# Layer zero routing: expert-share computation split into two scheduled work items on the Vector engine

A Trainium2 kernel in raw Bass, reviewed for correctness before it was run.

## The reference

~~~python
import numpy as np
import jax
import jax.numpy as jnp
def _softmax(x, axis=-1):
    return jax.nn.softmax(x, axis=axis)
def _gelu(x):
    return jax.nn.gelu(x, approximate=True)
def _silu(x):
    return jax.nn.silu(x)
def _sigmoid(x):
    return jax.nn.sigmoid(x)
def _layernorm(x, axis=-1, eps=1e-05):
    m = jnp.mean(x, axis=axis, keepdims=True)
    v = jnp.var(x, axis=axis, keepdims=True)
    return (x - m) / jnp.sqrt(v + eps)
def _scatter_add(tgt, idx, src, axis=0):
    return tgt.at[idx].add(src)
def _segment_sum(src, seg, n):
    return jax.ops.segment_sum(src, seg, n)
kernel_name = 'mk_seq_preln_d2_jaxref_r8_8dbafa'
def setup_inputs(seed: int=0):
    np.random.seed(seed)
    _w = jnp.asarray
    def _L0_attn_setup():
        import jax, jax.numpy as jnp
        import numpy as np
        N_EMBD = 128
        N_HEAD = 16
        SEQ = 256
        BATCH = 2
        NEG = -1000000000.0
        key = jax.random.key(seed)
        k0, k1, k2 = jax.random.split(key, 3)
        return {'hidden_states': jax.random.normal(k0, (BATCH, SEQ, N_EMBD), dtype=jnp.float32), 'w_attn': jax.random.normal(k1, (3 * N_EMBD, N_EMBD), dtype=jnp.float32) * 0.02, 'b_attn': jnp.zeros((3 * N_EMBD,), dtype=jnp.float32), 'w_proj': jax.random.normal(k2, (N_EMBD, N_EMBD), dtype=jnp.float32) * 0.02, 'b_proj': jnp.zeros((N_EMBD,), dtype=jnp.float32)}
    _L0_attn_in = _L0_attn_setup()
    def _L0_ffn_setup():
        import jax, jax.numpy as jnp
        import numpy as np
        D_MODEL = 128
        D_FF = 512
        NUM_EXPERTS = 8
        TOP_K = 2
        key = jax.random.key(seed)
        ks = jax.random.split(key, 8)
        s_in = 1.0 / np.sqrt(D_MODEL)
        s_ff = 1.0 / np.sqrt(D_FF)
        x = jax.random.normal(ks[0], (2, 256, D_MODEL), dtype=jnp.float32)
        Wg = jax.random.uniform(ks[1], (D_MODEL, NUM_EXPERTS), minval=-s_in, maxval=s_in, dtype=jnp.float32)
        bg = jax.random.uniform(ks[2], (NUM_EXPERTS,), minval=-s_in, maxval=s_in, dtype=jnp.float32)
        W1 = jax.random.uniform(ks[3], (NUM_EXPERTS, D_MODEL, D_FF), minval=-s_in, maxval=s_in, dtype=jnp.float32)
        b1 = jax.random.uniform(ks[4], (NUM_EXPERTS, D_FF), minval=-s_in, maxval=s_in, dtype=jnp.float32)
        W2 = jax.random.uniform(ks[5], (NUM_EXPERTS, D_FF, D_MODEL), minval=-s_ff, maxval=s_ff, dtype=jnp.float32)
        b2 = jax.random.uniform(ks[6], (NUM_EXPERTS, D_MODEL), minval=-s_ff, maxval=s_ff, dtype=jnp.float32)
        return {'x': x, 'Wg': Wg, 'bg': bg, 'W1': W1, 'b1': b1, 'W2': W2, 'b2': b2}
    _L0_ffn_in = _L0_ffn_setup()
    def _L1_attn_setup():
        import jax, jax.numpy as jnp
        import numpy as np
        B, T, E, H = (2, 256, 128, 16)
        HD = E // H
        def _xavier(key, shape):
            limit = float(np.sqrt(6.0 / (shape[0] + shape[1])))
            return jax.random.uniform(key, shape, dtype=jnp.float32, minval=-limit, maxval=limit)
        key = jax.random.key(seed)
        kx, kq, kk, kv = jax.random.split(key, 4)
        return {'x': jax.random.normal(kx, (B, T, E), dtype=jnp.float32), 'w_Q': _xavier(kq, (E, E)), 'w_K': _xavier(kk, (E, E)), 'w_V': _xavier(kv, (E, E))}
    _L1_attn_in = _L1_attn_setup()
    def _L1_ffn_setup():
        import jax, jax.numpy as jnp
        import numpy as np
        BLOCK = 16
        _GRID = jnp.array([0.0, 0.5, 1.0, 1.5, 2.0, 3.0, 4.0, 6.0], dtype=jnp.float32)
        _MID = jnp.array([0.25, 0.75, 1.25, 1.75, 2.5, 3.5, 5.0], dtype=jnp.float32)
        def fp4_quant_dequant(x):
            shape = x.shape
            xb = x.reshape(shape[:-1] + (shape[-1] // BLOCK, BLOCK))
            scale = jnp.max(jnp.abs(xb), axis=-1, keepdims=True) / 6.0
            scale = jnp.maximum(scale, jnp.float32(1e-12))
            xn = xb / scale
            idx = jnp.searchsorted(_MID, jnp.abs(xn))
            q = _GRID[idx] * jnp.sign(xn) * scale
            return q.reshape(shape)
        def fp4_linear(x, w):
            xq = fp4_quant_dequant(x)
            wq = fp4_quant_dequant(w)
            return jnp.einsum('bsk,nk->bsn', xq, wq)
        key = jax.random.key(seed)
        k1, k2, k3, k4 = jax.random.split(key, 4)
        H, I = (128, 352)
        x = jax.random.normal(k1, (4, 512, H), dtype=jnp.float32)
        w_gate = jax.random.normal(k2, (I, H), dtype=jnp.float32) * 0.02
        w_up = jax.random.normal(k3, (I, H), dtype=jnp.float32) * 0.02
        w_down = jax.random.normal(k4, (H, I), dtype=jnp.float32) * 0.02
        return {'x': x, 'w_gate': w_gate, 'w_up': w_up, 'w_down': w_down}
    _L1_ffn_in = _L1_ffn_setup()
    _d = {'L0_attn_hidden_states': _L0_attn_in['hidden_states'], 'L0_attn_w_attn': _L0_attn_in['w_attn'], 'L0_attn_b_attn': _L0_attn_in['b_attn'], 'L0_attn_w_proj': _L0_attn_in['w_proj'], 'L0_attn_b_proj': _L0_attn_in['b_proj'], 'L0_ffn_Wg': _L0_ffn_in['Wg'], 'L0_ffn_bg': _L0_ffn_in['bg'], 'L0_ffn_W1': _L0_ffn_in['W1'], 'L0_ffn_b1': _L0_ffn_in['b1'], 'L0_ffn_W2': _L0_ffn_in['W2'], 'L0_ffn_b2': _L0_ffn_in['b2'], 'L1_attn_w_Q': _L1_attn_in['w_Q'], 'L1_attn_w_K': _L1_attn_in['w_K'], 'L1_attn_w_V': _L1_attn_in['w_V'], 'L1_ffn_w_gate': _L1_ffn_in['w_gate'], 'L1_ffn_w_up': _L1_ffn_in['w_up'], 'L1_ffn_w_down': _L1_ffn_in['w_down']}
    _x0 = _d['L0_attn_hidden_states']
    _d['L0_attn_hidden_states'] = jax.random.normal(jax.random.fold_in(jax.random.key(seed), 1), (16, 512, 128), dtype=_x0.dtype)
    del _x0
    return _d
def reference(L0_attn_hidden_states, L0_attn_w_attn, L0_attn_b_attn, L0_attn_w_proj, L0_attn_b_proj, L0_ffn_Wg, L0_ffn_bg, L0_ffn_W1, L0_ffn_b1, L0_ffn_W2, L0_ffn_b2, L1_attn_w_Q, L1_attn_w_K, L1_attn_w_V, L1_ffn_w_gate, L1_ffn_w_up, L1_ffn_w_down):
    def _L0_attn_ref(hidden_states, w_attn, b_attn, w_proj, b_proj):
        import jax, jax.numpy as jnp
        import numpy as np
        N_EMBD = 128
        N_HEAD = 16
        SEQ = 256
        BATCH = 2
        NEG = -1000000000.0
        B, S, E = hidden_states.shape
        H = N_HEAD
        D = E // H
        qkv = hidden_states @ w_attn.T + b_attn
        q, k, v = jnp.split(qkv, 3, axis=-1)
        split = lambda t: t.reshape(B, S, H, D).transpose(0, 2, 1, 3)
        q, k, v = (split(q), split(k), split(v))
        w = jnp.einsum('bhnd,bhmd->bhnm', q, k) * jax.lax.rsqrt(float(D))
        mask = jnp.tril(jnp.ones((S, S), dtype=jnp.float32))
        w = jnp.where(mask > 0, w, NEG)
        w = jax.nn.softmax(w, axis=-1)
        attn = jnp.einsum('bhnm,bhmd->bhnd', w, v)
        attn = attn.transpose(0, 2, 1, 3).reshape(B, S, E)
        return attn @ w_proj.T + b_proj
    def _L0_ffn_ref(x, Wg, bg, W1, b1, W2, b2):
        import jax, jax.numpy as jnp
        import numpy as np
        D_MODEL = 128
        D_FF = 512
        NUM_EXPERTS = 8
        TOP_K = 2
        gate_logits = jnp.einsum('bsd,de->bse', x, Wg) + bg
        gate_probs = jax.nn.softmax(gate_logits, axis=-1)
        topk_probs, topk_idx = jax.lax.top_k(gate_probs, TOP_K)
        topk_probs = topk_probs / jnp.sum(topk_probs, axis=-1, keepdims=True)
        onehot = jax.nn.one_hot(topk_idx, NUM_EXPERTS, dtype=x.dtype)
        weights = jnp.einsum('bske,bsk->bse', onehot, topk_probs)
        h = jnp.einsum('bsd,edf->bsef', x, W1) + b1
        h = jax.nn.gelu(h, approximate=False)
        y = jnp.einsum('bsef,efd->bsed', h, W2) + b2
        return jnp.einsum('bsed,bse->bsd', y, weights)
    def _L1_attn_ref(x, w_Q, w_K, w_V):
        import jax, jax.numpy as jnp
        import numpy as np
        B, T, E, H = (2, 256, 128, 16)
        HD = E // H
        def _xavier(key, shape):
            limit = float(np.sqrt(6.0 / (shape[0] + shape[1])))
            return jax.random.uniform(key, shape, dtype=jnp.float32, minval=-limit, maxval=limit)
        Bs, Ts, Es = x.shape
        q = (x @ w_Q).reshape(Bs, Ts, H, HD).transpose(0, 2, 1, 3)
        k = (x @ w_K).reshape(Bs, Ts, H, HD).transpose(0, 2, 1, 3)
        v = (x @ w_V).reshape(Bs, Ts, H, HD).transpose(0, 2, 1, 3)
        scores = jnp.einsum('bhtd,bhsd->bhts', q, k) / jnp.sqrt(jnp.asarray(HD, x.dtype))
        probs = jax.nn.softmax(scores, axis=-1)
        attn = jnp.einsum('bhts,bhsd->bhtd', probs, v)
        return attn.transpose(0, 2, 1, 3).reshape(Bs, Ts, H * HD)
    def _L1_ffn_ref(x, w_gate, w_up, w_down):
        import jax, jax.numpy as jnp
        import numpy as np
        BLOCK = 16
        _GRID = jnp.array([0.0, 0.5, 1.0, 1.5, 2.0, 3.0, 4.0, 6.0], dtype=jnp.float32)
        _MID = jnp.array([0.25, 0.75, 1.25, 1.75, 2.5, 3.5, 5.0], dtype=jnp.float32)
        def fp4_quant_dequant(x):
            shape = x.shape
            xb = x.reshape(shape[:-1] + (shape[-1] // BLOCK, BLOCK))
            scale = jnp.max(jnp.abs(xb), axis=-1, keepdims=True) / 6.0
            scale = jnp.maximum(scale, jnp.float32(1e-12))
            xn = xb / scale
            idx = jnp.searchsorted(_MID, jnp.abs(xn))
            q = _GRID[idx] * jnp.sign(xn) * scale
            return q.reshape(shape)
        def fp4_linear(x, w):
            xq = fp4_quant_dequant(x)
            wq = fp4_quant_dequant(w)
            return jnp.einsum('bsk,nk->bsn', xq, wq)
        gate = fp4_linear(x, w_gate)
        y = fp4_linear(x, w_up)
        h = jax.nn.silu(gate) * y
        return fp4_linear(h, w_down)
    x = L0_attn_hidden_states
    x = x + _L0_attn_ref(_layernorm(x, axis=-1), L0_attn_w_attn, L0_attn_b_attn, L0_attn_w_proj, L0_attn_b_proj)
    x = x + _L0_ffn_ref(_layernorm(x, axis=-1), L0_ffn_Wg, L0_ffn_bg, L0_ffn_W1, L0_ffn_b1, L0_ffn_W2, L0_ffn_b2)
    x = x + _L1_attn_ref(_layernorm(x, axis=-1), L1_attn_w_Q, L1_attn_w_K, L1_attn_w_V)
    x = x + _L1_ffn_ref(_layernorm(x, axis=-1), L1_ffn_w_gate, L1_ffn_w_up, L1_ffn_w_down)
    return x
_drawn_inputs = setup_inputs
def setup_inputs(seed=0):
    import zlib
    import numpy as np
    out = dict(_drawn_inputs(seed))
    spreads = {'L0_attn_b_attn': (0.0, 0.1), 'L0_attn_b_proj': (0.0, 0.1)}
    factors = {'L0_attn_w_attn': 6.105,
     'L0_ffn_b1': 3.876,
     'L0_ffn_b2': 2.779,
     'L1_ffn_w_gate': 5.917,
     'L1_ffn_w_up': 5.798,
     'L1_ffn_w_down': 5.827}
    for name, (base, spread) in spreads.items():
        noise = np.random.default_rng([zlib.crc32(name.encode()), seed]).standard_normal(out[name].shape)
        drawn = base * np.exp(spread * noise) if base else spread * noise
        out[name] = jnp.asarray(drawn.astype(out[name].dtype))
    for name, factor in factors.items():
        out[name] = (out[name] * factor).astype(out[name].dtype)
    return out
~~~

## The kernel before

This version passed the check below.

Parts that the change does not touch are left out, as marked.

~~~python
from contextlib import ExitStack
import concourse.bass as bass
from concourse import mybir
P = 128
F32 = mybir.dt.float32
BF16 = mybir.dt.bfloat16
U32 = mybir.dt.uint32
I32 = mybir.dt.int32
ALU = mybir.AluOpType
ACT = mybir.ActivationFunctionType
X_AXIS = mybir.AxisListType.X
S = 512
TT = S // P
E = 128
H = 16
D = E // H
G = 4
HG = H // G
VW = 32
PARTS = 3
MAXROW = 96
HALF = P // 2
SLAB = PARTS * D
MAX_ROWS = (MAXROW, 32)
STACK_DMAS = 14
MAX_DMAS = 2 * PARTS
SCALE = float(D) ** -0.5
MINUS_ONES = -(1.0 + 0xBF80 * 2.0 ** -23)
MASKED = -1e30
LOWEST = -3.4028234663852886e38
EPS = 1e-5
QUADS = G * TT
UNITS = QUADS * HG
PSLOTS = 2 * HG
class Mem:
    def __init__(self, nc, ctx):
        self.nc, self.ctx = nc, ctx
    def sb(self, name, shape, dt=F32):
        return self.ctx.enter_context(self.nc.sbuf_tensor(name, shape, dt))
    def sem(self, name):
        return self.ctx.enter_context(self.nc.semaphore(name))
# ... lines 42 to 76 left out
NE = 8
FC = 4
HID = 352
CHUNKS = [(c, min(P, HID - c)) for c in range(0, HID, P)]
BLOCK = 16
QUANT_STEPS = 5
UP = 2.0 ** 22
LEAST = 1.5 * 2.0 ** 22
SIXTH_AND_MORE = (1.0 + 2.0 ** -22) / 6.0
# ... lines 86 to 135 left out
STEP = 2
ST = STEP * TT
TILE = 128
PAIR = 2
FIRST_TILES = 8
RUNS = 2 * NE
LANES = 4
S_BANKS = 3
T_BANKS = 4
S_PAIRS = 2
T_BANKS_1 = 3
AHEAD = 10
# ... lines 148 to 176 left out
            b, rest = divmod(s - offset, QUADS)
            if rest == 0 and 0 <= b < self.NB and b in self.only.get(kind, (b,)) and (not batches or b in batches[0]):
                found.append((kind, b, k))
        return found
ROUTE_STEPS = 13
def routed_rows(NB):
    return NB * S + TILE
def expert_tiles(NB):
    most = 2 * NB * S // TILE + NE - 1
    return -(-most // PAIR) * PAIR
def spare_tiles(NB):
    return expert_tiles(NB) - 2 * NB * S // TILE
def layer_zero(nc, m, psum, dram, NB):
    wqk, wv, x = m["wqk0"], m["wv0"], m["x"]
    ident, ident_bf = m["ident"], m["ident_bf"]
    s_banks, t_banks, pv_bank = psum[0:S_BANKS], psum[S_BANKS:S_BANKS + T_BANKS], psum[7]
    scratch = dram["scratch"]
    LN = 7
    F = 12
    region, TC = routed_rows(NB), -(-expert_tiles(NB) // P)
    WIDTH = {b: 2 if b < NB - 2 else 1 for b in range(NB) if b % 2 or b >= NB - 2}
    STEP_AT = {b: n for n, b in enumerate(sorted(WIDTH))}
    LAST_OF = {b: next(e for e in sorted(WIDTH) if e >= b) for b in range(NB)}
    RING = {"xnT": "t", "qk": "t", "v": "s", "rowmax": "t", "out": "s", "attnT": "t", "proj": "s",
            "x2T": "t", "gate": "s", "rank": "s", "count": "s"}
    MIDDLE = [("rowmax", g, 4 * g + 6) for g in range(G)] + [("out", g, F + 4 * g + 6) for g in range(G)] + [
        ("xnT", 0, -18), ("attnT", 0, F + 20), ("x2T", 0, F + 29)]
    END = [("v", 0, -3), ("qk", 0, -14), ("qk", 1, -13), ("proj", 0, F + 21), ("gate", 0, F + 31), ("rank", 0, F + 36),
           ("count", 0, F + 39)]
    ACT_WORK = [("normalise2", 0, F + 26), ("normalise2", 1, F + 27), ("ratio", 0, F + 34)]
    DVE_WORK = [("clear_keys", 0, -25), ("first_normalise", 0, -21), ("clear_keys", 1, -20), ("key_rows", 0, -20),
                ("first_split", 0, -11), ("second_keys", 0, -2), ("second_keys", 1, -2), ("second_rows", 0, -2)]
    DVE_WORK += [("stats", 0, -24), ("stats2", 0, F + 22), ("best", 0, F + 32), ("which", 0, F + 33), ("chosen", 0, F + 34),
                ("find", 0, F + 36), ("before", 0, F + 37), ("shares", 0, F + 38)]
    POOL_WORK = [("split_max", g, 4 * g + 4) for g in range(G)]
    POOL_WORK += [("clear_queries", 0, -24), ("factors", 0, -23), ("normalise", 0, -21), ("clear_values", 0, -21), ("masks", 0, -20),
                  ("split", 0, -13), ("split", 1, -11), ("bias", 0, -9), ("second_values", 0, 0), ("second_queries", 0, 0),
                  ("first_bias", 0, 1),
                  ("factors2", 0, F + 24)] + [("scatter", k, F + 40 + k, set(range(NB)) - {NB - 2}) for k in range(2 * 2 * TT)]
    POOL_WORK += [("scatter", k, F + 39 + max(0, k - 2), {NB - 2}) for k in range(2 * 2 * TT)]
    SP_WORK = [("max_out", g, 4 * g + 7) for g in range(G)] + [("parts", 0, -11), ("parts", 1, -9)]
    SP_WORK += [("first_queries", g, (-7, -4, 0, 4)[g]) for g in range(G)]
    SP_WORK += [("stack", g, (-7, -4, 0, 4)[g]) for g in range(G)] + [("load_x", 0, -31)]
    ACT_WORK += [("first_parts", 0, -10)] + [("first_keys", g, (-9, -1, 0, 3)[g]) for g in range(G)]
    ONLY = {kind: set(WIDTH) for kind in ("gate", "rank", "ratio", "best", "which", "chosen", "find", "before", "shares", "scatter")}
    ONLY["count"] = {NB - 1}
    FIRST_BATCH = ("clear_keys", "key_rows", "second_keys", "second_rows", "clear_queries", "clear_values", "masks", "second_values",
                   "second_queries", "first_normalise", "first_split", "first_bias", "first_parts", "first_keys", "first_queries")
    ONLY.update({kind: {0} for kind in FIRST_BATCH})
    ONLY.update({kind: set(range(1, NB)) for kind in ("normalise", "bias", "stack")})
    ONLY["load_x"] = set(range(2, NB))
    FIRST, LAST = -30, QUADS * (NB - 1) + F + 40
    uses = Uses(NB, MIDDLE, END, RING, FIRST, LAST, F, ONLY, False)
    at, due = uses.at, uses.due
    slots = range(FIRST, LAST)
    first = lambda t: t * P
    keys = lambda t: (t + 1) * P
    with ExitStack() as ctx:
        mem = Mem(nc, ctx)
        sb = lambda name, shape, dt=F32: mem.sb("l0_" + name, shape, dt)
        sem = lambda name: mem.sem("l0_" + name)
        q_stack, k_stack, v_aug = m["q_stack"], m["k_stack"], m["v_aug"]
        probs = sb("probs", [P, PSLOTS, S])
        stats, mean_var, rstd = sb("stats", [P, TT, 6]), sb("mean_var", [P, TT, 2]), sb("rstd", [P, 4, TT])
        xn, xnT = sb("xn", [P, TT, E]), sb("xnT", [P, S])
        qk_f = [sb("q_f", [P, S]), sb("k_f", [P, S])]
        qk_parts = [sb("q_parts", [P, PARTS, S], BF16), sb("k_parts", [P, PARTS, S], BF16)]
        rowmax = sb("rowmax", [P, 2, HG * TT])
        rowmax_parts = sb("rowmax_parts", [P, PARTS, HG * TT], BF16)
        rowmax_rest = sb("rowmax_rest", [P, HG * TT])
        rowmaxT = sb("rowmaxT", [PARTS * HG * TT, P], BF16)
        oT, recip, attn = sb("oT", [P, S]), sb("recip", [P, TT * HG]), sb("attn", [P, 2, TT, E])
        attnT = sb("attnT", [P, S])
        stats2, mean_var2, rstd2 = sb("stats2", [P, TT, 6]), sb("mean_var2", [P, TT, 2]), sb("rstd2", [P, 4, TT])
        xn2 = [sb(f"xn2_{i}", [P, TT, E]) for i in range(4)]
        x2nT = sb("x2nT", [P, 2, S])
        logits, top = sb("logits", [P, ST, NE]), sb("top", [P, ST, 8])
        top_at, chosen = sb("top_at", [P, ST, 8], U32), sb("chosen", [P, ST, 2])
        gap, ratio, total, share = sb("gap", [P, ST]), sb("ratio", [P, ST]), sb("total", [P, ST]), sb("share", [P, ST, 2])
        selected, placed = sb("selected", [P, ST, 2, NE]), sb("placed", [P, ST, 2, NE])
        either, place = sb("either", [P, ST, NE], BF16), sb("place", [P, ST, NE])
        in_step, before = sb("in_step", [P, NE]), sb("before", [P, NE], BF16)
        slot_f, slot = sb("slot_f", [P, ST * 2]), [sb(f"slot{i}", [P, ST * 2], I32) for i in range(2)]
        slots_f, experts_f = m["slots_f"], m["experts_f"]
# ... lines 261 to 284 left out
        CONSTS, TABLE_MADE = 11, len(WIDTH) + 19
        FIRST_WEIGHTS, ALL_WEIGHTS = 16 * 4, 16 * 6
        def group_end(kind, b, g):
            return at[(kind, QUADS * b + TT * g + TT - 1, HG - 1)] + 1
        def step_tiles(b):
            w = WIDTH[b]
            return w * TT, [(b - w + 1 + t // TT, t % TT) for t in range(w * TT)]
        def parts_of(which):
# ... lines 293 to 313 left out
        def _(sp):
# ... lines 315 to 359 left out
            for s in slots:
# ... lines 361 to 365 left out
                for kind, b, k in due(SP_WORK, s):
# ... lines 367 to 374 left out
                    if kind == "load_x":
                        load_x(sp, b)
            sp.wait_ge(table, len(WIDTH) + 3)
            for e in range(NE // 2):
                fill_end(sp, e)
            sp.wait_ge(filled, 16 * (NE + spare_tiles(NB)))
        @block.gpsimd
        def _(pool):
# ... lines 383 to 405 left out
            def constants():
# ... lines 407 to 409 left out
                nc.gpsimd.memset(zeros[:, :, :], 0.0).then_inc(const, 1)
                nc.gpsimd.memset(before[:, :], 0.0).then_inc(const, 1)
                nc.gpsimd.iota(region_i[:, :], [[region, NE]], base=0, channel_multiplier=0).then_inc(const, 1)
                nc.gpsimd.iota(tile_i[:, :], [[P, TC]], base=0, channel_multiplier=1).then_inc(const, 1)
# ... lines 414 to 481 left out
            def factors2(b):
# ... lines 483 to 493 left out
                nc.gpsimd.tensor_scalar(r, t, -1.0, None, ALU.mult).then_inc(ln2_step, 1)
            def scatter(b, k):
                n = STEP_AT[b]
                if k == 0:
                    pool.wait_ge(slot_ready, n + 1)
                bb, t = step_tiles(b)[1][k // 2]
                nc.gpsimd.indirect_dma_start(
                    out=dram["rows_in"], out_offset=bass.IndirectOffsetOnAxis(ap=slot[n % 2][:, k:k + 1], axis=0),
                    in_=xn2[bb % 4][:, t, :], in_offset=None).then_inc(scattered[bb % 4], 16)
            identities()
            for s in slots:
                if s == 0:
                    constants()
                for kind, b, k in due(POOL_WORK, s):
# ... lines 508 to 533 left out
                    if kind == "factors2":
                        factors2(b)
                    if kind == "scatter" and k < 2 * TT * WIDTH[b]:
                        scatter(b, k)
            for k in range(2 * TT):
                scatter(NB - 1, k)
            for i in range(4):
                pool.wait_ge(scattered[i], 16 * 2 * TT * (NB // 4))
        @block.tensor
        def _(pe):
# ... lines 544 to 637 left out
            def turned_x2(b):
# ... lines 639 to 642 left out
                last.then_inc(t_mm, 1)
            def gate(b):
                pe.wait_ge(t_read, at[("x2T", b, 0)] + 1)
                bank = s_bank(("gate", b, 0))
                for i, (bb, t) in enumerate(step_tiles(b)[1]):
                    last = nc.tensor.matmul(bank[:, i * NE:(i + 1) * NE], x2nT[:, bb % 2, t * P:(t + 1) * P],
                                            m["w_gate_e"][:, :], start=True, stop=True)
                last.then_inc(s_mm, 1)
            def rank(b):
                pe.wait_ge(const, CONSTS)
                n, w = STEP_AT[b], step_tiles(b)[0]
                pe.wait_ge(step, ROUTE_STEPS * n + 6)
                bank = s_bank(("rank", b, 0))
                nc.tensor.matmul(bank[:, 0:w * NE], earlier[:, :], either[:, 0:w, :].rearrange("p t e -> p (t e)"),
                                 start=True, stop=False, skip_group_check=True)
                for t in range(w - 1):
                    nc.tensor.matmul(bank[:, (t + 1) * NE:w * NE], ones[:, :],
                                     either[:, t, :].unsqueeze(1).broadcast_to([P, w - 1 - t, NE]),
                                     start=False, stop=False, skip_group_check=True)
                nc.tensor.matmul(bank[:, 0:w * NE], ones[:, :], before[:, :].unsqueeze(1).broadcast_to([P, w, NE]),
                                 start=False, stop=True, skip_group_check=True).then_inc(s_mm, 1)
            def counted(b):
                pe.wait_ge(step, ROUTE_STEPS * STEP_AT[b] + 10)
                bank = s_bank(("count", b, 0))
                nc.tensor.matmul(bank[:, 0:NE], ones[:, :], before[:, :], start=True, stop=True).then_inc(s_mm, 1)
            for s in slots:
                e, a = uses.exp_quad(s), uses.max_quad(s)
# ... lines 670 to 688 left out
                for kind, b, k in due(END, s):
# ... lines 690 to 693 left out
                    if kind == "proj":
                        projected(b)
                    if kind == "gate":
                        gate(b)
                    if kind == "rank":
                        rank(b)
                    if kind == "count":
                        counted(b)
# ... lines 702 to 707 left out
        def _(act):
# ... lines 709 to 711 left out
            def exp(a, j):
                bank = written(("exp", a, j))
                c0 = first(a % TT)
                if a >= 2:
                    act.wait_ge(pv_done, a - 1)
                nc.scalar.activation(probs[:, (a * HG + j) % PSLOTS, c0:S], bank[:, c0:S], ACT.Exp, scale=SCALE).then_inc(t_read, 1)
            def read(kind, b, k):
                bank = written((kind, b, k))
# ... lines 720 to 738 left out
                if kind == "x2T":
                    if b >= 2:
                        act.wait_ge(s_mm, at[("gate", LAST_OF[b - 2], 0)] + 1)
                    nc.scalar.copy(x2nT[:, b % 2, :], bank[:, :]).then_inc(t_read, 1)
            def take_out(b, g):
# ... lines 744 to 776 left out
            def ratios(b):
                n, w = STEP_AT[b], step_tiles(b)[0]
                act.wait_ge(step, ROUTE_STEPS * n + 3)
                if n >= 1:
                    act.wait_ge(step, ROUTE_STEPS * n)
                nc.scalar.activation(ratio[:, 0:w], gap[:, 0:w], ACT.Exp).then_inc(ratio_ready, 1)
            load_weights()
            for s in slots:
# ... lines 785 to 796 left out
                for kind, b, k in due(ACT_WORK, s):
# ... lines 798 to 801 left out
                    if kind == "normalise2":
                        normalise2(b, k)
                    if kind == "ratio":
                        ratios(b)
            act.wait_ge(table, len(WIDTH) + 3)
            for e in range(NE // 2, NE):
                fill_end(act, e)
        @block.vector
        def _(dve):
# ... lines 811 to 826 left out
            def read(kind, b, k):
# ... lines 828 to 851 left out
                if kind == "proj":
                    dve.wait_ge(x_biased, b + 1)
                    nc.vector.tensor_tensor(x[:, b, :], bank[:, :], x[:, b, :], ALU.add).then_inc(s_read, 1)
                if kind == "gate":
                    w = step_tiles(b)[0]
                    if STEP_AT[b] == 0:
                        dve.wait_ge(all_loaded, ALL_WEIGHTS)
                        dve.wait_ge(masks_set, 4)
                    nc.vector.tensor_tensor(logits[:, 0:w, :], bank[:, 0:w * NE].rearrange("p (t e) -> p t e", t=w),
                                            m["bg"][:, :].unsqueeze(1).broadcast_to([P, w, NE]), ALU.add).then_inc(s_read, 1)
                if kind == "rank":
                    w = step_tiles(b)[0]
                    nc.vector.tensor_tensor(place[:, 0:w, :], bank[:, 0:w * NE].rearrange("p (t e) -> p t e", t=w),
                                            region_at[:, :].unsqueeze(1).broadcast_to([P, w, NE]), ALU.add).then_inc(s_read, 1)
# ... lines 866 to 900 left out
            def best_two(b):
                base, w = ROUTE_STEPS * STEP_AT[b], step_tiles(b)[0]
                dve.wait_ge(s_read, at[("gate", b, 0)] + 1)
                for t in range(w):
                    last = nc.vector.max(top[:, t, :], logits[:, t, :])
                last.then_inc(step, 1)
            def which_two(b):
                base, w = ROUTE_STEPS * STEP_AT[b], step_tiles(b)[0]
                dve.wait_ge(step, base + 1)
                for t in range(w):
                    last = nc.vector.max_index(top_at[:, t, :], top[:, t, :], logits[:, t, :])
                last.then_inc(step, 1)
            def choose(b):
                n, w = STEP_AT[b], step_tiles(b)[0]
                base = ROUTE_STEPS * n
                dve.wait_ge(step, base + 2)
                if n >= 1:
                    dve.wait_ge(ratio_ready, n)
                nc.vector.tensor_tensor(gap[:, 0:w], top[:, 0:w, 1], top[:, 0:w, 0], ALU.subtract).then_inc(step, 1)
                nc.vector.tensor_copy(chosen[:, 0:w, :], top_at[:, 0:w, 0:2]).then_inc(step, 1)
                dve.wait_ge(step, base + 4)
                nc.vector.tensor_tensor(selected[:, 0:w, :, :], chosen[:, 0:w, :].unsqueeze(3).broadcast_to([P, w, 2, NE]),
                                        m["expert_ids"][:, :].unsqueeze(1).unsqueeze(1).broadcast_to([P, w, 2, NE]),
                                        ALU.is_equal).then_inc(step, 1)
                dve.wait_ge(step, base + 5)
                nc.vector.tensor_tensor(either[:, 0:w, :], selected[:, 0:w, 0, :], selected[:, 0:w, 1, :], ALU.add).then_inc(step, 1)
            def find_rows(b):
                n, w = STEP_AT[b], step_tiles(b)[0]
                base, c0 = ROUTE_STEPS * n, (b - WIDTH[b] + 1) * TT * 2
                dve.wait_ge(s_read, at[("rank", b, 0)] + 1)
                nc.vector.tensor_tensor(placed[:, 0:w, :, :], selected[:, 0:w, :, :],
                                        place[:, 0:w, :].unsqueeze(2).broadcast_to([P, w, 2, NE]), ALU.mult).then_inc(step, 1)
                dve.wait_ge(step, base + 7)
                nc.vector.tensor_reduce(slot_f[:, 0:2 * w], placed[:, 0:w, :, :].rearrange("p t k e -> p (t k) e"), X_AXIS, ALU.add
                                        ).then_inc(step, 1)
                dve.wait_ge(step, base + 8)
                if n >= 2:
                    earlier_step = sorted(WIDTH)[n - 2]
                    for bb in range(earlier_step - WIDTH[earlier_step] + 1, earlier_step + 1):
                        dve.wait_ge(scattered[bb % 4], 16 * 2 * TT * (bb // 4 + 1))
                nc.vector.tensor_copy(slot[n % 2][:, 0:2 * w], slot_f[:, 0:2 * w]).then_inc(slot_ready, 1)
                nc.vector.tensor_copy(slots_f[:, c0:c0 + 2 * w], slot_f[:, 0:2 * w])
                nc.vector.tensor_copy(experts_f[:, c0:c0 + 2 * w], chosen[:, 0:w, :].rearrange("p t k -> p (t k)")).then_inc(table, 1)
            def add_before(b):
                w, base = step_tiles(b)[0], ROUTE_STEPS * STEP_AT[b]
                dve.wait_ge(const, CONSTS)
                nc.vector.tensor_reduce(in_step[:, :], either[:, 0:w, :].rearrange("p t e -> p e t"), X_AXIS, ALU.add
                                        ).then_inc(step, 1)
                dve.wait_ge(step, base + 9)
                nc.vector.tensor_tensor(before[:, :], before[:, :], in_step[:, :], ALU.add).then_inc(step, 1)
            def shares(b):
                n, w = STEP_AT[b], step_tiles(b)[0]
                base, c0 = ROUTE_STEPS * n, (b - WIDTH[b] + 1) * TT * 2
                dve.wait_ge(ratio_ready, n + 1)
                nc.vector.tensor_scalar(total[:, 0:w], ratio[:, 0:w], 1.0, None, ALU.add).then_inc(step, 1)
                dve.wait_ge(step, base + 11)
                nc.vector.reciprocal(share[:, 0:w, 0], total[:, 0:w]).then_inc(step, 1)
                dve.wait_ge(step, base + 12)
                nc.vector.tensor_tensor(share[:, 0:w, 1], ratio[:, 0:w], share[:, 0:w, 0], ALU.mult).then_inc(step, 1)
                dve.wait_ge(step, base + 13)
                nc.vector.tensor_copy(m["shares"][:, c0:c0 + 2 * w], share[:, 0:w, :].rearrange("p t k -> p (t k)"))
            for s in slots:
                for j in range(HG):
                    if j == HG // 2:
                        for kind, b, k in due(MIDDLE, s):
                            if RING[kind] == "s":
                                read(kind, b, k)
                    if uses.max_quad(s) is not None:
                        take_max(uses.max_quad(s), j)
                for kind, b, k in due(END, s):
                    if RING[kind] == "s":
                        read(kind, b, k)
                for kind, b, k in due(DVE_WORK, s):
                    if kind == "clear_keys":
                        zero(nc.vector, k_stack[0], k_cleared[0], slice(k * H // 2, (k + 1) * H // 2))
                    if kind == "second_keys":
                        zero(nc.vector, k_stack[1], k_cleared[1], slice(k * H // 2, (k + 1) * H // 2))
                    if kind == "key_rows":
                        key_rows(0)
                    if kind == "second_rows":
                        key_rows(1)
                    if kind == "first_normalise":
                        first_normalise()
                    if kind == "first_split":
                        first_split()
                    if kind == "stats":
                        dve.wait_ge(m["x_loaded"][b % 4], 16 * (b // 4 + 1))
                        statistics(b, stats_done, stats, mean_var, (ln_step, LN * b))
                    if kind == "stats2":
                        dve.wait_ge(s_read, at[("proj", b, 0)] + 1)
                        statistics(b, stats2_done, stats2, mean_var2, (ln2_step, LN * b))
                    if kind == "best":
                        best_two(b)
                    if kind == "which":
                        which_two(b)
                    if kind == "chosen":
                        choose(b)
                    if kind == "find":
                        find_rows(b)
                    if kind == "before":
                        add_before(b)
                    if kind == "shares":
                        shares(b)
            made = [len(WIDTH)]
            def after(instruction):
                instruction.then_inc(table, 1)
                made[0] += 1
                dve.wait_ge(table, made[0])
            wide = lambda a, n: a.unsqueeze(1).broadcast_to([P, n, RUNS])
            dve.wait_ge(s_read, at[("count", NB - 1, 0)] + 1)
            after(nc.vector.tensor_tensor(end_f[:, :], count[:, :], region_at[:, :], ALU.add))
            after(nc.vector.tensor_copy(m["fill_at"][:, :], end_f[:, :]))
            after(nc.vector.tensor_scalar(tiles[:, :], count[:, :], 1.0 / TILE, 0.5 - 0.5 / TILE, ALU.mult, ALU.add))
            after(nc.vector.tensor_scalar(tiles[:, :], tiles[:, :], 1.5 * 2.0 ** 23, 1.5 * 2.0 ** 23, ALU.add, ALU.subtract))
            after(nc.vector.tensor_scalar(lengths[:, 0:NE], tiles[:, :], float(FIRST_TILES), None, ALU.min))
            after(nc.vector.tensor_tensor(lengths[:, NE:RUNS], tiles[:, :], lengths[:, 0:NE], ALU.subtract))
            after(nc.vector.tensor_tensor(by_run[:, :, :], upto[:, :, :], wide(lengths[:, :], RUNS), ALU.mult))
            after(nc.vector.tensor_reduce(ends[:, :], by_run[:, :, :], X_AXIS, ALU.add))
            after(nc.vector.tensor_tensor(starts[:, :], ends[:, :], lengths[:, :], ALU.subtract))
            after(nc.vector.tensor_tensor(passed[:, :, :], tile_no[:, :].unsqueeze(2).broadcast_to([P, TC, RUNS]),
                                          wide(ends[:, :], TC), ALU.is_ge))
            after(nc.vector.tensor_reduce(expert_f[:, :], passed[:, :, :], X_AXIS, ALU.add))
            later = passed[:, :, NE - 1]
            after(nc.vector.scalar_tensor_tensor(row_f[:, :], later, float(FIRST_TILES), tile_no[:, :], ALU.mult, ALU.add))
            after(nc.vector.scalar_tensor_tensor(expert_f[:, :], later, -float(NE), expert_f[:, :], ALU.mult, ALU.add))
            after(nc.vector.tensor_tensor(passed[:, :, :], passed[:, :, :], wide(lengths[:, :], TC), ALU.mult))
            after(nc.vector.tensor_reduce(start_f[:, :], passed[:, :, :], X_AXIS, ALU.add))
            after(nc.vector.tensor_tensor(row_f[:, :], row_f[:, :], start_f[:, :], ALU.subtract))
            after(nc.vector.tensor_scalar(row_f[:, :], row_f[:, :], float(TILE), None, ALU.mult))
            after(nc.vector.tensor_scalar(tile_of[:, 0:TC], expert_f[:, :], NE - 1.0, None, ALU.min))
            after(nc.vector.scalar_tensor_tensor(tile_of[:, TC:2 * TC], expert_f[:, :], float(region), row_f[:, :], ALU.mult, ALU.add))
            assert made[0] == TABLE_MADE
            dve.wait_ge(tiles_turned, 1)
            nc.vector.tensor_copy(m["tile_expert"][0:1, :], pv_bank[0:1, 0:TC * P])
            nc.vector.tensor_copy(m["tile_row"][0:1, :], pv_bank[0:1, TC * P:2 * TC * P])
def experts(nc, m, psum, dram, NB):
    ident = m["ident"]
    xT_bank, h_bank, y_bank = psum[0:2], psum[2:6], psum[6:8]
    NJ, BOTH = expert_tiles(NB) // PAIR, PAIR * TILE
    last_row = NE * routed_rows(NB) + (FIRST_TILES + spare_tiles(NB) - 1) * TILE
    CH, FIRST_SLOTS, CHUNKS_OF_SLOTS = NB * TT * 2, 0, 4
    weights4, turns = fp4_weights(dram), fp4_turns(m)
    FIRST_PART, PARTS4 = 3, 3
    SLOT_STEPS, LN = 7 + 5 * CHUNKS_OF_SLOTS, 7
    FIRST_TURN = FIRST_PART + PARTS4 * len(weights4) + 4
    FIRST_STACK = FIRST_PART + PARTS4 * len(weights4)
    GATHER, ROWS, FACTORS, NORMALISE = (38, 46), (36, 51), (45, 60), (42, 57)
    XNT, KEYS, QUERIES, VALUES = (43, 58), 45, 47, 49
    SPLIT, PARTS_OUT, STACK = (49, 47), (52, 50), (53, 52)
    with ExitStack() as ctx:
# ... lines 1051 to 1055 left out
        warm = sb("warm", [P, 1])
        rank, later = sb("rank", [P, CH]), sb("later", [P, CH])
        first_move, later_move = sb("first_move", [P, NE]), sb("later_move", [P, NE])
        is_expert, moved = (sb(n, [P, CH // CHUNKS_OF_SLOTS, NE]) for n in ("is_expert", "moved"))
# ... lines 1060 to 1270 left out
        def _(dve):
# ... lines 1272 to 1299 left out
            def final_slots(n):
# ... lines 1301 to 1304 left out
                if n == 0:
                    after(nc.vector.scalar_tensor_tensor(rank[:, :], experts_f[:, :], -float(routed_rows(NB)), slots_f[:, :], ALU.mult, ALU.add))
                    after(nc.vector.tensor_scalar(later[:, :], rank[:, :], float(FIRST_TILES * TILE), None, ALU.is_ge))
                    after(nc.vector.tensor_tensor(later_move[:, :], starts[:, NE:RUNS], starts[:, 0:NE], ALU.subtract))
                    after(nc.vector.tensor_scalar(later_move[:, :], later_move[:, :], float(TILE), -float(FIRST_TILES * TILE), ALU.mult, ALU.add))
# ... lines 1310 to 1320 left out
                if n == 2 * CHUNKS_OF_SLOTS + 1:
                    after(nc.vector.tensor_tensor(rank[:, :], rank[:, :], later[:, :], ALU.add))
                    after(nc.vector.tensor_copy(m["slots"][:, :], rank[:, :]))
            def first_rows(b, t):
                rows = chosen_rows[:, 2 * t:2 * t + 2, :]
                tile = x[:, b, t * E:(t + 1) * E]
                c0, base = 2 * (TT * b + t), 2 * (TT * b + t)
                share = m["shares"][:, c0:c0 + 2].unsqueeze(2).broadcast_to([P, 2, E])
                dve.wait_ge(gathered[t], 32 * (b + 1))
                if b >= 1 and t == 0:
# ... lines 1331 to 1419 left out
def layer_one(nc, m, psum, dram, NB, out):
# ... lines 1421 to 1424 left out
    NC = len(CHUNKS)
    LN = 7
    F = AHEAD
    RING = {"xnT": "t", "qk": "t", "v": "t", "rowmax": "t", "out": "s",
            "xqT": "t", "gate": "t", "up": "s", "turn": "t", "down": "t",
            "last_xqT": "t", "last_gate": "t", "last_up": "s", "last_turn": "t", "last_down": "s"}
    LAST_ONE, LATE = {NB - 1}, {NB - 2}
    EARLY, FULL, THIRD = set(range(NB - 2)), set(range(NB - 3)), {NB - 3}
    MIDDLE = [("rowmax", g, 4 * g + 6) for g in range(G)] + [
# ... lines 1434 to 1437 left out
    END = [("out", g, F + 4 * g + 6) for g in range(G)] + [("v", 0, 0), ("qk", 0, -9), ("qk", 1, -8)] + [
        (kind, k, at_, batches) for at_, batches in ((F + 33, EARLY), (F + 28, LATE))
        for kind, k in (("gate", 0), ("gate", 1), ("up", 0), ("gate", 2), ("gate", 3), ("up", 1))]
    END += [("down", 0, F + 45, EARLY), ("down", 1, F + 53, FULL), ("down", 1, F + 46, THIRD),
            ("down", 0, F + 37, LATE), ("down", 1, F + 37, LATE)]
# ... lines 1443 to 1445 left out
    ACT_WORK = [("first_keys", g, 3 * (g - 2)) for g in range(2, G)]
# ... lines 1447 to 1451 left out
    DVE_WORK = [("stats", 0, -20), ("stats4", 0, F + 22, EARLY), ("xlargest", 0, F + 25, EARLY),
# ... lines 1453 to 1462 left out
    POOL_WORK = [("split_max", g, 4 * g + 5) for g in range(G)]
# ... lines 1464 to 1473 left out
    SP_WORK = [("max_out", g, 4 * g + 7) for g in range(G)] + [("parts", 0, -6), ("parts", 1, -5)]
# ... lines 1475 to 1477 left out
    ONLY = {kind: {0} for kind in ("first_keys", "first_queries")}
    ONLY["third_gather"] = {2}
    ONLY["gather"] = set(range(3, NB))
    ONLY.update({kind: set(range(2, NB)) for kind in ("combine", "stats", "factors", "normalise", "xnT")})
    ONLY.update({kind: set(range(1, NB)) for kind in ("qk", "v", "split", "parts", "stack")})
    FIRST, LAST = 0, QUADS * (NB - 1) + F + 41
    uses = Uses(NB, MIDDLE, END, RING, FIRST, LAST, F, ONLY, True)
    at, due = uses.at, uses.due
    slots = range(FIRST, LAST)
    with ExitStack() as ctx:
# ... lines 1488 to 1584 left out
        def _(pool):
# ... lines 1586 to 1595 left out
            def combine(b, part):
                pair = chosen_rows[:, :, :].rearrange("p (t k) e -> p t k e", k=2)
                if part == 0:
                    share = of_batch(m["shares"], b).unsqueeze(2).broadcast_to([P, 2 * TT, E])
                    pool.wait_ge(gathered, 16 * 2 * TT * (b - 1))
                    nc.gpsimd.tensor_tensor(chosen_rows[:, :, :], chosen_rows[:, :, :], share, ALU.mult).then_inc(combined, 1)
# ... lines 1602 to 1647 left out
            def split_max(b, g):
# ... lines 1649 to 1651 left out
                if n >= 1:
                    before = divmod(n - 1, G)
                    pool.wait_ge(t_mm, at[("rowmax", *before)] + 1)
                    pool.wait_ge(rowmax_step, 4 * n)
                nc.gpsimd.tensor_copy(parts[:, 0, :], src).then_inc(rowmax_step, 1)
# ... lines 1657 to 1735 left out
        def _(pe):
# ... lines 1737 to 1807 left out
            def turned_xq(b):
# ... lines 1809 to 1812 left out
                last.then_inc(t_mm, 1)
            def gate(b, t):
                if t == 0:
                    pe.wait_ge(t_read, at[("xqT", b, 0)] + 1)
                bank = t_bank(("gate", b, t))
                nc.tensor.matmul(bank[:, 0:HID], xqT[:, t * P:(t + 1) * P], m["w_in_T"][:, 0, :],
                                 start=True, stop=True).then_inc(t_mm, 1)
# ... lines 1820 to 1881 left out
            for s in slots:
# ... lines 1883 to 1905 left out
                for kind, b, k in due(END, s):
# ... lines 1907 to 1910 left out
                    if kind == "v":
                        values(b)
                    if kind == "gate":
                        gate(b, k)
                    if kind == "up":
                        up(b, k)
# ... lines 1917 to 1925 left out
        def _(act):
# ... lines 1927 to 1934 left out
            def read(kind, b, k):
# ... lines 1936 to 1954 left out
                if kind == "xqT":
                    if b >= 1:
                        act.wait_ge(s_mm, at[("up", b - 1, 1)] + 1)
                    nc.scalar.copy(xqT[:, :], bank[:, :]).then_inc(t_read, 1)
                if kind == "gate":
                    if b >= 1:
                        act.wait_ge(h_rounded, b)
# ... lines 1962 to 2037 left out
        def _(dve):
# ... lines 2039 to 2049 left out
            def read(kind, b, k):
# ... lines 2051 to 2064 left out
                if kind == "up":
                    tiles = h[:, 2 * k * HID:2 * (k + 1) * HID]
                    each = tiles.rearrange("p (t n) -> p t n", t=2)
                    dve.wait_ge(t_read, at[("gate", b, 2 * k + 1)] + 1)
                    nc.vector.tensor_tensor(each, each, bank[:, :].rearrange("p (t n) -> p t n", t=2)[:, :, 0:HID],
                                            ALU.mult).then_inc(s_read, 1)
# ... lines 2071 to 2199 left out
def build(nc, ins, out, NB):
    with ExitStack() as ctx:
        mem = Mem(nc, ctx)
        dram = dict(ins)
        dram["rows_in"] = nc.dram_tensor("rows_in", [NE * routed_rows(NB) + (FIRST_TILES + spare_tiles(NB)) * TILE, E], F32, kind="Internal").ap()
        dram["rows_out"] = nc.dram_tensor("rows_out", [expert_tiles(NB), TILE, E], F32, kind="Internal").ap()
        dram["b1_by_expert"] = dram["b1"].rearrange("p (e c) -> p e c", e=NE)
        dram["scratch"] = nc.dram_tensor("scratch", [2, PARTS, P, S], BF16, kind="Internal").ap()
# ... lines 2208 to 2222 left out
        m["slots"] = mem.sb("slots", [P, NB * TT * 2], I32)
        m["shares"] = mem.sb("shares", [P, NB * TT * 2])
        m["tile_row"], m["tile_expert"] = (mem.sb(n, [P, -(-expert_tiles(NB) // P) * P], I32) for n in ("tile_row", "tile_expert"))
        m["fill_at"] = mem.sb("fill_at", [P, NE], I32)
# ... lines 2227 to 2233 left out
        m["bank_pairs"] = [ctx.enter_context(nc.psum_tensor(f"pair{i}", [P, 2 * S], F32)) for i in range(2)]
        psum = [pair[:, k * S:(k + 1) * S] for pair in m["bank_pairs"] for k in range(2)]
        psum += [ctx.enter_context(nc.psum_tensor(f"bank{i}", [P, S], F32)) for i in range(4, 8)]
# ... lines 2237 to 2267 left out
def kernel(**inputs):
# ... lines 2269 to 2272 left out
    ins = {k: nc.dram_tensor(f"in_{k}", list(v.shape), mybir.dt.from_np(v.dtype), kind="ExternalInput").ap()
           for k, v in arrays.items()}
    out = nc.dram_tensor("out", list(arrays["x"].shape), F32, kind="ExternalOutput").ap()
# ... lines 2276 to 2279 left out
~~~

## The change

The share computation for the two chosen experts is divided into `total_of`, which forms one plus the ratio and its reciprocal, and `shares`, which forms the second share and copies both into `m["shares"]`. The two halves are scheduled at `F + 39` and `F + 40` in place of one item at `F + 38`. This places other queue work between the dependent small Vector operations and gives ScalarE's exponential more time to finish. The arithmetic and the thirteen `step` increments per routing step are meant to stay as they were.

~~~diff
--- before.py
+++ after.py
@@ -206,9 +206,9 @@
     ACT_WORK = [("normalise2", 0, F + 26), ("normalise2", 1, F + 27), ("ratio", 0, F + 34)]
     DVE_WORK = [("clear_keys", 0, -25), ("first_normalise", 0, -21), ("clear_keys", 1, -20), ("key_rows", 0, -20),
                 ("first_split", 0, -11), ("second_keys", 0, -2), ("second_keys", 1, -2), ("second_rows", 0, -2)]
     DVE_WORK += [("stats", 0, -24), ("stats2", 0, F + 22), ("best", 0, F + 32), ("which", 0, F + 33), ("chosen", 0, F + 34),
-                ("find", 0, F + 36), ("before", 0, F + 37), ("shares", 0, F + 38)]
+                ("find", 0, F + 36), ("before", 0, F + 37), ("total", 0, F + 39), ("shares", 0, F + 40)]
     POOL_WORK = [("split_max", g, 4 * g + 4) for g in range(G)]
     POOL_WORK += [("clear_queries", 0, -24), ("factors", 0, -23), ("normalise", 0, -21), ("clear_values", 0, -21), ("masks", 0, -20),
                   ("split", 0, -13), ("split", 1, -11), ("bias", 0, -9), ("second_values", 0, 0), ("second_queries", 0, 0),
                   ("first_bias", 0, 1),
@@ -217,9 +217,9 @@
     SP_WORK = [("max_out", g, 4 * g + 7) for g in range(G)] + [("parts", 0, -11), ("parts", 1, -9)]
     SP_WORK += [("first_queries", g, (-7, -4, 0, 4)[g]) for g in range(G)]
     SP_WORK += [("stack", g, (-7, -4, 0, 4)[g]) for g in range(G)] + [("load_x", 0, -31)]
     ACT_WORK += [("first_parts", 0, -10)] + [("first_keys", g, (-9, -1, 0, 3)[g]) for g in range(G)]
-    ONLY = {kind: set(WIDTH) for kind in ("gate", "rank", "ratio", "best", "which", "chosen", "find", "before", "shares", "scatter")}
+    ONLY = {kind: set(WIDTH) for kind in ("gate", "rank", "ratio", "best", "which", "chosen", "find", "before", "total", "shares", "scatter")}
     ONLY["count"] = {NB - 1}
     FIRST_BATCH = ("clear_keys", "key_rows", "second_keys", "second_rows", "clear_queries", "clear_values", "masks", "second_values",
                    "second_queries", "first_normalise", "first_split", "first_bias", "first_parts", "first_keys", "first_queries")
     ONLY.update({kind: {0} for kind in FIRST_BATCH})
@@ -947,15 +947,18 @@
                 nc.vector.tensor_reduce(in_step[:, :], either[:, 0:w, :].rearrange("p t e -> p e t"), X_AXIS, ALU.add
                                         ).then_inc(step, 1)
                 dve.wait_ge(step, base + 9)
                 nc.vector.tensor_tensor(before[:, :], before[:, :], in_step[:, :], ALU.add).then_inc(step, 1)
-            def shares(b):
+            def total_of(b):
                 n, w = STEP_AT[b], step_tiles(b)[0]
-                base, c0 = ROUTE_STEPS * n, (b - WIDTH[b] + 1) * TT * 2
+                base = ROUTE_STEPS * n
                 dve.wait_ge(ratio_ready, n + 1)
                 nc.vector.tensor_scalar(total[:, 0:w], ratio[:, 0:w], 1.0, None, ALU.add).then_inc(step, 1)
                 dve.wait_ge(step, base + 11)
                 nc.vector.reciprocal(share[:, 0:w, 0], total[:, 0:w]).then_inc(step, 1)
+            def shares(b):
+                n, w = STEP_AT[b], step_tiles(b)[0]
+                base, c0 = ROUTE_STEPS * n, (b - WIDTH[b] + 1) * TT * 2
                 dve.wait_ge(step, base + 12)
                 nc.vector.tensor_tensor(share[:, 0:w, 1], ratio[:, 0:w], share[:, 0:w, 0], ALU.mult).then_inc(step, 1)
                 dve.wait_ge(step, base + 13)
                 nc.vector.tensor_copy(m["shares"][:, c0:c0 + 2 * w], share[:, 0:w, :].rearrange("p t k -> p (t k)"))
@@ -998,8 +1001,10 @@
                     if kind == "find":
                         find_rows(b)
                     if kind == "before":
                         add_before(b)
+                    if kind == "total":
+                        total_of(b)
                     if kind == "shares":
                         shares(b)
             made = [len(WIDTH)]
             def after(instruction):
~~~

## The check

The check is the build for the chip, then a run in the instruction-level simulator with its race detector on. The run must end, and the outputs must be finite and agree with the reference within bounds. The ways it can end:

A. it passes
B. a data race: two accesses to the same memory (SBUF, PSUM or DRAM) that nothing orders, a PSUM bank conflict among them
C. a semaphore race: a wait that different increments can meet, or an increment or clear that is not ordered with a wait and can change what the wait sees
D. deadlock or hang: instructions wait on each other for ever, whether the build finds the cycle, the simulator stops, or the run times out
E. NaN or inf turns up in an output or on the way
F. wrong values: finite, but they differ from the reference by more than the check allows
G. a read of memory that was never written or still holds another tile's data, or an access out of bounds
H. the build refuses the kernel: no space, an operand or instruction that the hardware rules do not allow, or a check of the builder such as low-precision accumulation
I. the chip stops the program with an error

## The review, before the run

**Semaphore `step`.** Per routing step the order on the Vector queue is:
- `best` gives 1 and `which` gives 2.
- `chosen` gives 3 to 6.
- `find` gives 7 and 8.
- `before` gives 9 and 10.
- `total` gives 11 and 12.
- `shares` gives 13.

Slots F+32 to F+40 keep that order. The next step's `best` is at least 16 slots later (F+48), so no two steps interleave. The waits `base + 11`, `base + 12` and `base + 13` still name the right increments.

**`ratio`.** ScalarE rewrites it only after `act.wait_ge(step, ROUTE_STEPS * n)`, which covers the earlier step's multiply. DVE reads it after `ratio_ready >= n + 1`. Both reads, in `total_of` and in `shares`, come before increment 13. This is safe.

**`total` and `share`.** DVE alone writes and reads them, and semaphores order each read after its write. The next reciprocal comes a whole step after the unsignalled copy, and in between DVE waits on increments of its own later instructions, as before.

**Deadlock.** `total_of` waits for an ACT item at F+34, and ACT's waits are for this step's third increment, which `chosen` gives at F+34, and for an earlier step's thirteenth increment. For every step with a successor, F+40 comes before the successor's F+34 (F+50 in the same frame). No cycle exists. `counted` needs `base + 10`, which is still reached.

**Names and filters.** `"total"` is added to `ONLY`, so `total_of` runs only for batches in `WIDTH`. Both kinds are dispatched in the DVE loop. Shapes and dtypes are unchanged.

**Slot range: least trust.** The engines iterate `slots = range(FIRST, LAST)` with `LAST = QUADS * (NB - 1) + F + 40`.
- An item at offset o for batch b is due at slot `QUADS * b + o`.
- With NB = 16, QUADS = 16 and F = 12, LAST is 292 and the final slot run is 291.
- `total` for b = 15 is due at 240 + 51 = 291, so it runs.
- `shares` for b = 15 is due at 240 + 52 = 292, which is outside the range.
- For b = 14 it is due at 276, so that step is fine. Only the last of the nine steps is lost.

Pool's `scatter` items for the last batch also fall at F+40 and beyond, but they have an explicit tail: `for k in range(2 * TT): scatter(NB - 1, k)`. The Vector engine's tail after the loop goes straight to the `count` and table work and never calls `shares`. The old offset F+38 was inside the range.

**Consequence.** For b = 15, `WIDTH` is 1, `c0 = (15 - 1 + 1) * 4 * 2 = 120` and `w = 4`. Columns 120 to 127 of `m["shares"]`, which has 128 columns, are never written. The buffer is allocated in `build` as its own SBUF tensor, and no visible line clears it.

No visible wait notices the omission. The copy carries no increment, and `step` simply ends one short, with no later step to wait for it. The table waits count `table`, not `step`. So layer zero should finish.

Layer one then schedules `combine` for `range(2, NB)`. For b = 15 it reads `of_batch(m["shares"], b)` and multiplies `chosen_rows` by it. The simulator's fill for never-written memory is NaN, so batch 15 turns NaN in `chosen_rows`. From there it goes into the residual, the layer norm and the output.

By cause this is a read of unwritten memory. It is most likely to be reported as NaN, because the fill is what reveals it.

**Races.** The skipped item removes accesses and adds none, and in this kernel no later access relies on its two `step` waits or its increment, so the detector should have nothing new to report.

Chances: A 3%, B 2%, C 1%, D 3%, E 52%, F 3%, G 34%, H 1%, I 1%.

Forecast: E

## The result

The version read memory that it had not written, or went out of bounds.

~~~text
RuntimeError: Attempt to read data for sbuf tensor shares (id: 33) accessed memory that's uninitialized
~~~

## The repair

A later version passed the same check. Against the failing version:

~~~diff
--- before.py
+++ after.py
@@ -201,19 +201,20 @@
             "x2T": "t", "gate": "s", "rank": "s", "count": "s"}
     MIDDLE = [("rowmax", g, 4 * g + 6) for g in range(G)] + [("out", g, F + 4 * g + 6) for g in range(G)] + [
         ("xnT", 0, -18), ("attnT", 0, F + 20), ("x2T", 0, F + 29)]
     END = [("v", 0, -3), ("qk", 0, -14), ("qk", 1, -13), ("proj", 0, F + 21), ("gate", 0, F + 31), ("rank", 0, F + 36),
            ("count", 0, F + 39)]
     ACT_WORK = [("normalise2", 0, F + 26), ("normalise2", 1, F + 27), ("ratio", 0, F + 34)]
     DVE_WORK = [("clear_keys", 0, -25), ("first_normalise", 0, -21), ("clear_keys", 1, -20), ("key_rows", 0, -20),
                 ("first_split", 0, -11), ("second_keys", 0, -2), ("second_keys", 1, -2), ("second_rows", 0, -2)]
     DVE_WORK += [("stats", 0, -24), ("stats2", 0, F + 22), ("best", 0, F + 32), ("which", 0, F + 33), ("chosen", 0, F + 34),
-                ("find", 0, F + 36), ("before", 0, F + 37), ("total", 0, F + 39), ("shares", 0, F + 40)]
+                ("find", 0, F + 36), ("before", 0, F + 37), ("total", 0, F + 39, set(range(NB - 1))), ("shares", 0, F + 40, set(range(NB - 1))),
+                 ("total", 0, F + 38, {NB - 1}), ("shares", 0, F + 38, {NB - 1})]
     POOL_WORK = [("split_max", g, 4 * g + 4) for g in range(G)]
     POOL_WORK += [("clear_queries", 0, -24), ("factors", 0, -23), ("normalise", 0, -21), ("clear_values", 0, -21), ("masks", 0, -20),
                   ("split", 0, -13), ("split", 1, -11), ("bias", 0, -9), ("second_values", 0, 0), ("second_queries", 0, 0),
                   ("first_bias", 0, 1),
                   ("factors2", 0, F + 24)] + [("scatter", k, F + 40 + k, set(range(NB)) - {NB - 2}) for k in range(2 * 2 * TT)]
     POOL_WORK += [("scatter", k, F + 39 + max(0, k - 2), {NB - 2}) for k in range(2 * 2 * TT)]
     SP_WORK = [("max_out", g, 4 * g + 7) for g in range(G)] + [("parts", 0, -11), ("parts", 1, -9)]
     SP_WORK += [("first_queries", g, (-7, -4, 0, 4)[g]) for g in range(G)]
     SP_WORK += [("stack", g, (-7, -4, 0, 4)[g]) for g in range(G)] + [("load_x", 0, -31)]
~~~

## Why

The fault is an item scheduled one slot past the end of the loop. The change put `("shares", 0, F + 40)` into `DVE_WORK`. The bound was left at `FIRST, LAST = -30, QUADS * (NB - 1) + F + 40`, and every engine walks `slots = range(FIRST, LAST)`, which stops one short of `LAST`.

`due` uses `b, rest = divmod(s - offset, QUADS)` and accepts an item only when `rest == 0`. An item with offset o for batch b therefore comes due at slot `QUADS * b + o`. For the last batch, `shares` comes due at `QUADS * (NB - 1) + F + 40`, which is exactly `LAST`. This holds for any NB.

With F = 12, `QUADS = 16`, and NB = 16 (from the 16 sequences of the input):
- The last slot walked is 291.
- `total` for batch 15 is due at 240 + 51 = 291 and runs.
- `shares` for batch 15 is due at 240 + 52 = 292 and never runs.
- `shares` for batch 14 is due at 276 and runs, so only the last routing step loses its `shares` item.

For batch 15, `WIDTH` is 1, so `c0` is 120 and `w` is 4. The skipped copy into `m["shares"]` would have filled columns 120 to 127, the last eight of 128. The tail after the Vector loop goes on to the expert table and does not call `shares`. The final copy carries no increment. The skipped multiply leaves `step` one short, and outside the skipped `shares` no printed wait asks for that value. So nothing printed stops the program before the columns are read.

The message names the tensor `shares` and calls it uninitialized, which fits those columns. It does not name the reading instruction. Among the printed lines, `combine` in `layer_one` is the reader that reaches batch 15. It is scheduled for `set(range(2, NB))` and reads `of_batch(m["shares"], b)`. That it was the instruction that tripped is an inference.

The repair gives `total` and `shares` batch sets. Every batch but the last keeps F + 39 and F + 40. The last gets `("total", 0, F + 38, {NB - 1}), ("shares", 0, F + 38, {NB - 1})`, which is slot 290 and inside the range. `total` stands before `shares` in the list, and `before` is a slot earlier, so the increments still come in the order 11, 12, 13.

The essential part is the `{NB - 1}` entry for `shares`. Removing the last batch from the F + 40 entry changes nothing that runs, because slot 292 is not walked. Moving `total` of the last batch was not needed for range, since 291 was already walked. It must still precede `shares`, so once `shares` sits at F + 38, `total` has to be there or earlier, and its F + 39 entry has to leave the last batch out, or `total_of` would run twice for it. The repair is a cure: the copy is now executed. It has no unrelated lines.

Raising `LAST` by one would also reach slot 292, but it is not a clean repair (not run). `("scatter", k, F + 40 + k, ...)` with k = 0 would then come due for the last batch, and the tail `scatter(NB - 1, k)` would issue it a second time.

## On a chip

Yes: the copy is missing from the program itself, so a chip would scale the last batch's expert rows by whatever bytes lie in those eight columns, with no error expected, and that batch's output would be wrong unless those bytes happened to be the right shares. This rests on the code; what SBUF would hold there is not shown.

## The review in hindsight

The review found the cause and chose another letter. The deciding step was right: it computed that `shares` for b = 15 "is due at 240 + 52 = 292, which is outside the range". It then checked the Vector tail, set it against Pool's explicit `scatter(NB - 1, k)` tail, and worked out columns 120 to 127.

The step that went wrong is "It is most likely to be reported as NaN, because the fill is what reveals it." That assumed, without checking, that the read would be let through and only the value noticed later. The simulator objected to the read itself, before any output could be judged. The review had already written "By cause this is a read of unwritten memory", which is what G describes. The first failure comes where an instruction reads the missing columns, ahead of anything computed from them.

## What to carry to other kernels

When a work item in a slot-scheduled kernel moves to a later offset, compute its slot for the last batch and compare it with the loop's exclusive upper bound. Then look for a tail that picks up what falls outside. A dropped item whose increments no remaining wait asks for can leave every wait satisfied, so satisfied waits do not show that the work ran. Such a skipped write may first appear as a refused read of the buffer, ahead of any NaN in an output.
